# A change to a kernel

A Trainium2 kernel in Tile for eight cores. Each change is traced through the code before it is run; then its result is given, and at the end why.

## The inputs

From the reference program:

~~~python
kernel_name = 'mk_macaron_d1_jaxref_r8_813a41'
~~~

The reference program's inputs, by name, type and shape, before any split over the cores:

~~~text
L0_attn_x: bfloat16 [16, 512, 128]
L0_attn_Wq: bfloat16 [128, 128]
L0_attn_bq: bfloat16 [128]
L0_attn_Wk: bfloat16 [128, 128]
L0_attn_bk: bfloat16 [128]
L0_attn_Wv: bfloat16 [128, 128]
L0_attn_bv: bfloat16 [128]
L0_attn_Wo: bfloat16 [128, 128]
L0_attn_bo: bfloat16 [128]
L0_attn_head_mask: bfloat16 [16]
L0_ffn_gate_w: bfloat16 [8, 128]
L0_ffn_w_gate: bfloat16 [8, 128, 176]
L0_ffn_w_up: bfloat16 [8, 128, 176]
L0_ffn_w_down: bfloat16 [8, 176, 128]
L0_ffn_sw_gate: bfloat16 [128, 352]
L0_ffn_sw_up: bfloat16 [128, 352]
L0_ffn_sw_down: bfloat16 [352, 128]
~~~

## The kernel

This version passes the check below.

~~~python
import concourse.bass as bass
import concourse.tile as tile
from concourse import mybir
from concourse.masks import make_identity
BF = mybir.dt.bfloat16
HF = mybir.dt.float16
F32 = mybir.dt.float32
ACT = mybir.ActivationFunctionType
OP = mybir.AluOpType
AX = mybir.AxisListType
ET = mybir.EngineType
NB = 2
T = 512
NT = 4
D = 128
E = 8
F = 176
NR = 11
NS = 3
SF = 352
NC = NR + NS
Q = 256
SCALE = 8 ** -0.5
KAPPA = 7.1
RC_MIN, RC_MAX = 1e-34, 1e28
CHUNKS = [NR, NR + 1, NR + 2] + list(range(NR))
def input_shard_spec():
    return {"L0_attn_x": (("core_a", "core_b", "hbm"), None, None)}
class K:
    pass
def run(gen):
    for _ in gen:
        pass
class Fill:
    def __init__(self, rate):
        self.rate, self.credit, self.now, self.chains, self.late = rate, 0.0, 0, [], []
    def flush(self):
        late, self.late = self.late, []
        for f in late:
            f()
    def add(self, gen, front=False, want=None):
        c = K()
        c.gen, c.last = gen, self.now if want is None else self.now - 9
        c.want = next(gen, None) if want is None else want
        if c.want is not None:
            self.chains.insert(0, c) if front else self.chains.append(c)
    def step(self):
        self.now += 1
        self.heavy = 0
        self.credit = min(self.credit + self.rate, max(2.0, self.rate))
        bank = False
        for c in list(self.chains):
            while c.want is not None:
                flags, wait = c.want
                if self.now - c.last < wait or ("a" in flags and bank) or ("h" in flags and self.credit < 1.0):
                    break
                bank = bank or "a" in flags
                if "h" in flags:
                    self.credit -= 1.0
                    self.heavy += 1
                c.last = self.now
                c.want = next(c.gen, None)
            if c.want is None:
                self.chains.remove(c)
    def drain(self):
        while self.chains:
            self.flush()
            self.step()
        self.flush()
def load_weights(s):
    nc, tc, ins, cp = s.nc, s.tc, s.ins, s.const
    s.xin = [cp.tile([128, NT, D], BF, name=f"xin{b}") for b in range(NB)]
    def load_x(b):
        nc.sync.dma_start(out=s.xin[b][:], in_=ins["L0_attn_x"][b].rearrange("(p t) d -> p t d", t=NT))
    def load(eng, name, shape, src, dt=BF):
        t = cp.tile(shape, dt, name=name)
        eng.dma_start(out=t[:], in_=src)
        return t
    load_x(0)
    s.gw = load(nc.scalar, "gw", [E, D], ins["L0_ffn_gate_w"][:, :])
    s.swg = cp.tile([128, NS * 128], BF, name="swg")
    s.swu = cp.tile([128, NS * 128], BF, name="swu")
    s.swd = cp.tile([128, NS, D], BF, name="swd")
    nc.scalar.dma_start(out=s.swg[:, 0:SF], in_=ins["L0_ffn_sw_gate"][:, :])
    nc.sync.dma_start(out=s.swu[:, 0:SF], in_=ins["L0_ffn_sw_up"][:, :])
    s.wg = load(nc.scalar, "wg", [128, E, F], ins["L0_ffn_w_gate"].rearrange("e d f -> d e f"))
    s.wu = load(nc.sync, "wu", [128, E, F], ins["L0_ffn_w_up"].rearrange("e d f -> d e f"))
    s.raw = {n: load(nc.sync, "raw" + n, [128, 128], ins["L0_attn_" + n][:, :]) for n in ("Wk", "Wq", "Wv", "Wo")}
    s.wd = load(nc.sync, "wd", [128, NR, D], ins["L0_ffn_w_down"].rearrange("e (r j) d -> (e r) j d", j=NR))
    nc.sync.dma_start(out=s.swd[:, 0:2, :], in_=ins["L0_ffn_sw_down"][0:256, :].rearrange("(c p) d -> p c d", p=128))
    nc.sync.dma_start(out=s.swd[0:96, 2, :], in_=ins["L0_ffn_sw_down"][256:352, :])
    s.bpad = {}
    for n in ("bk", "bq"):
        s.bpad[n] = cp.tile([128, 4], BF, name=n + "_pad")
        nc.vector.memset(s.bpad[n][:], 1.0 if n == "bk" else 0.0)
        nc.sync.dma_start(out=s.bpad[n][0:128:4, :], in_=ins["L0_attn_" + n].rearrange("(g i) -> i g", g=4))
    load_x(1)
    def col(name, n):
        return load(nc.sync, name + "_c", [n, 1], ins["L0_attn_" + name].rearrange("(p o) -> p o", o=1))
    s.bq_b, s.bk_b, s.bv_b = col("bq", 128), col("bk", 128), col("bv", 128)
    s.hm_b = col("head_mask", 16)
    s.bo_b = load(nc.sync, "bo_r", [1, 128], ins["L0_attn_bo"].rearrange("(o d) -> o d", o=1))
    s.identh = cp.tile([128, 128], HF, name="identh")
    make_identity(nc, s.identh[:])
    s.ident = cp.tile([128, 128], BF, name="ident")
    nc.vector.tensor_copy(s.ident[:], s.identh[:])
    s.mhalf = cp.tile([128, NT], F32, name="mhalf")
    nc.vector.memset(s.mhalf[:], -0.5)
    s.tb = cp.tile([128, E], F32, name="tb")
    for e in range(E):
        nc.vector.memset(s.tb[:, e:e + 1], -1e-5 * e)
    s.onesq = cp.tile([128, 128], BF, name="onesq")
    nc.vector.memset(s.onesq[:], 1.0)
    s.zero = cp.tile([128, T], BF, name="zero")
    nc.vector.memset(s.zero[:], 0.0)
    nc.vector.memset(s.swg[:, SF:], 0.0)
    nc.vector.memset(s.swu[:, SF:], 0.0)
    nc.vector.memset(s.swd[96:128, 2, :], 0.0)
    s.kp = [cp.tile([128, 4, T], HF, name=f"kp{b}") for b in range(NB)]
    s.qp = [cp.tile([128, 4, T], HF, name=f"qp{b}") for b in range(NB)]
    s.vp = [cp.tile([128, NT, 16, 32], HF, name=f"vp{b}") for b in range(NB)]
    nc.vector.memset(s.vp[0][:], 0.0)
    nc.vector.memset(s.vp[0][:, :, :, 8:9], 1.0)
    nc.gpsimd.memset(s.kp[1][:], 1.0)
    warm(s, 9)
    ps = s.acc([128, 512], BF, "wT_ps")
    nc.tensor.transpose(ps[:, 0:E], s.gw[:], s.ident[0:E, 0:E])
    s.gwT = cp.tile([128, E], BF, name="gwT")
    nc.vector.tensor_copy(s.gwT[:], ps[:, 0:E])
def warm(s, n):
    sp = s.sp.tile([128, 2, T], F32, name="sp")
    for i in range(n):
        s.nc.tensor.matmul(sp[:, i % 2, :], s.onesq[:], s.zero[:], start=True, stop=True)
def clear_pads(s):
    nc, cp = s.nc, s.const
    s.wpad = {}
    for n in ("Wk", "Wq"):
        s.wpad[n] = cp.tile([128, 4, 32, 4], BF, name="pad" + n)
        nc.gpsimd.memset(s.wpad[n][:], 0.0)
    s.selh = cp.tile([16, 128], BF, name="selh")
    nc.gpsimd.memset(s.selh[:], 1.0)
    nc.gpsimd.affine_select(out=s.selh[:], in_=s.selh[:], pattern=[[1, 128]], compare_op=OP.is_ge,
                            fill=0.0, base=0, channel_multiplier=-8)
    nc.gpsimd.affine_select(out=s.selh[:], in_=s.selh[:], pattern=[[-1, 128]], compare_op=OP.is_ge,
                            fill=0.0, base=7, channel_multiplier=8)
    s.wsq = cp.tile([128, 2, 128], BF, name="wsq")
    for i, n in enumerate(("Wk", "Wq")):
        nc.gpsimd.tensor_tensor(s.wsq[:, i, :], s.raw[n][:], s.raw[n][:], OP.mult)
def attn_weights(s):
    nc, cp, raw = s.nc, s.const, s.raw
    ps = s.acc([128, 4, 128], BF, "wT_ps")
    for i, n in enumerate(("Wk", "Wq", "Wv", "Wo")):
        nc.tensor.transpose(ps[:, i, :], raw[n][:], s.ident[:])
    wall = cp.tile([128, 4, 128], BF, name="wall")
    nc.scalar.copy(wall[:], ps[:])
    s.wT = {n: wall[:, i, :] for i, n in enumerate(("Wk", "Wq", "Wv", "Wo"))}
    for n in ("Wk", "Wq"):
        nc.gpsimd.tensor_copy(s.wpad[n][:, :, :, 0], s.wT[n].rearrange("p (g i) -> p g i", g=4))
    yield
    pw = s.acc([128, 512], F32, "ws_ps")
    nc.tensor.matmul(pw[:, 0:256], s.onesq[:], s.wsq[:].rearrange("p a b -> p (a b)"), start=True, stop=True)
    w2 = cp.tile([128, 2], F32, name="w2")
    nc.vector.tensor_reduce(w2[:], pw[:, 0:256].rearrange("p (a b) -> p a b", a=2), AX.X, OP.add)
    pr = cp.tile([128, 1], F32, name="w2p")
    nc.vector.tensor_scalar(pr[:], w2[:, 0:1], w2[:, 1:2], None, OP.mult)
    sh = cp.tile([128, 1], F32, name="shf")
    nc.gpsimd.tensor_tensor(sh[:], pr[:], s.mhalf[:, 0:1], OP.pow)
    yield
    yield
    pm = s.acc([128, 512], F32, "wm_ps")
    nc.tensor.matmul(pm[:, 0:1], s.selh[:], s.hm_b[:], start=True, stop=True)
    hm = cp.tile([128, 1], F32, name="hm")
    nc.vector.tensor_copy(hm[:], pm[:, 0:1])
    s.woT = cp.tile([128, 128], BF, name="woT")
    nc.vector.tensor_scalar(s.woT[:], s.wT["Wo"], hm[:], None, OP.mult)
    yield
    shift = cp.tile([128, 1], F32, name="shift")
    nc.vector.tensor_scalar(shift[:], sh[:], pr[:], -KAPPA / 128 / SCALE, OP.mult, OP.mult)
    row = cp.tile([128, 1], F32, name="shrow")
    nc.vector.tensor_reduce(row[:], s.ident[:, 1:128:32], AX.X, OP.add)
    s.col = cp.tile([128, 1], F32, name="shcol")
    nc.vector.tensor_scalar(s.col[:], row[:], shift[:], None, OP.mult)
    s.bias = {}
    for n, t, c in (("bkp", s.bpad["bk"], 4), ("bqp", s.bpad["bq"], 4), ("bk", s.bk_b, 1), ("bq", s.bq_b, 1)):
        s.bias[n] = cp.tile([128, c], F32, name=n + "_f")
        if n == "bqp":
            nc.vector.tensor_scalar(s.bias[n][:], t[:], s.col[:], None, OP.add)
        else:
            nc.vector.tensor_copy(s.bias[n][:], t[:])
    bvr = cp.tile([128, 128], BF, name="bvr")
    nc.vector.tensor_copy(bvr[:], s.bv_b[:].to_broadcast([128, 128]))
    yield
    pb = s.acc([128, 512], F32, "wb_ps")
    nc.tensor.matmul(pb[:, 0:128], bvr[:], s.woT[:], start=True, stop=False)
    nc.tensor.matmul(pb[:, 0:128], s.onesq[0:1, :], s.bo_b[:], start=False, stop=True)
    s.bfin = cp.tile([128, 128], F32, name="bfin")
    nc.vector.tensor_copy(s.bfin[:], pb[:, 0:128])
    yield
def norm_pair(s, x, t0, xn):
    nc = s.nc
    st = s.work.tile([128, 2, 6], F32, name="ln_st")
    mv = s.work.tile([128, 2, 2], F32, name="ln_mv")
    rs = s.work.tile([128, 2], F32, name="ln_rs")
    for t in range(2):
        nc.vector.bn_stats(st[:, t, :], x[:, t0 + t, :])
    for t in range(2):
        nc.vector.bn_aggr(mv[:, t, :], st[:, t, :])
    nc.vector.tensor_scalar(rs[:], mv[:, :, 1], 1e-5, None, OP.add)
    p = nc.gpsimd.tensor_tensor(rs[:], rs[:], s.mhalf[:, 0:2], OP.pow)
    def apply():
        for t in range(2):
            nc.vector.tensor_scalar(xn[:, t0 + t, :], x[:, t0 + t, :], mv[:, t, 0:1], rs[:, t:t + 1],
                                    OP.subtract, OP.mult)
    return p, apply
def layernorm(s, x, nt):
    xn = s.work.tile([128, NT, D], HF, name="ln_xn")
    parts = [norm_pair(s, x, t0, xn) for t0 in range(0, nt, 2)]
    for _, apply in parts:
        apply()
    return xn, parts[-1][0]
def flip(s, xn, nt, out):
    nc = s.nc
    ps = s.acc([128, NT, 128], HF, "tr_ps")
    for t in range(nt):
        nc.tensor.transpose(ps[:, t, :], xn[:, t, :], s.identh[:])
    nc.vector.tensor_copy(out, ps[:, 0:nt, :].rearrange("p a b -> p (a b)"))
def logits(s, xT, nt):
    nc = s.nc
    sh = [128, nt, E]
    def tl(name, shape, dt=F32):
        return s.work.tile([128, NT] + shape, dt, name=name)[:, 0:nt]
    pl = s.acc([128, NT, E], F32, "rt_ps")[:, 0:nt]
    for t in range(nt):
        nc.tensor.matmul(pl[:, t, :], xT[:, 128 * t:128 * t + 128], s.gwT[:], start=True, stop=True)
    lg = tl("rt_lg", [E])
    nc.vector.tensor_tensor(lg, pl, s.tb[:].unsqueeze(1).to_broadcast(sh), OP.add)
    top = tl("rt_top", [8])
    for t in range(nt):
        nc.vector.max(top[:, t, :], lg[:, t, :])
    dl = tl("rt_dl", [E])
    nc.vector.tensor_tensor(dl, lg, top[:, :, 0:1].to_broadcast(sh), OP.subtract)
    mk = tl("rt_mk", [E])
    nc.vector.tensor_tensor(mk, lg, top[:, :, 1:2].to_broadcast(sh), OP.is_ge)
    return dl, mk
def combine(s, dl, mk, nt):
    nc = s.nc
    sh = [128, nt, E]
    def tl(name, shape, dt=F32):
        return s.work.tile([128, NT] + shape, dt, name=name)[:, 0:nt]
    ex = tl("rt_ex", [E])
    nc.scalar.activation(ex, dl, ACT.Exp)
    em = tl("rt_em", [E])
    nc.vector.tensor_tensor(em, ex, mk, OP.mult)
    s12 = tl("rt_s12", [])
    nc.vector.tensor_reduce(s12, em, AX.X, OP.add)
    z = tl("rt_z", [])
    nc.vector.tensor_reduce(z, ex, AX.X, OP.add)
    dn = tl("rt_dn", [])
    nc.vector.scalar_tensor_tensor(dn, z, 1e-20, s12, OP.mult, OP.add)
    rc = tl("rt_rc", [])
    nc.vector.reciprocal(rc, dn)
    cw = tl("rt_cw", [E])
    nc.vector.scalar_tensor_tensor(cw, em, 2.5, rc.unsqueeze(2).to_broadcast(sh), OP.mult, OP.mult)
    cr = tl("rt_cr", [E, 16], HF)
    nc.gpsimd.tensor_copy(cr, cw.unsqueeze(3).to_broadcast([128, nt, E, 16]))
    return cr
def spread(s, cr, nt, tl, eng):
    nc = s.nc
    pc = tl
    for t in range(nt):
        nc.tensor.matmul(pc[:, 128 * t:128 * t + 128], cr[:, t].rearrange("p e r -> p (e r)"), s.identh[:],
                         start=True, stop=True)
    cb = s.work.tile([128, T], HF, name="rt_cb")
    eng(cb[:, 0:128 * nt], pc[:, 0:128 * nt])
    return cb
def gate_up(s, c, xT, pg, pu):
    nc = s.nc
    wgv = s.wg[:].rearrange("d e (r j) -> d j (e r)", j=NR)
    wuv = s.wu[:].rearrange("d e (r j) -> d j (e r)", j=NR)
    lg = wgv[:, c] if c < NR else s.swg[:, 128 * (c - NR):128 * (c - NR) + 128]
    lu = wuv[:, c] if c < NR else s.swu[:, 128 * (c - NR):128 * (c - NR) + 128]
    nc.tensor.matmul(pg, lg, xT, start=True, stop=True)
    nc.tensor.matmul(pu, lu, xT, start=True, stop=True)
def down(s, h, t, py):
    nc = s.nc
    for k, c in enumerate(CHUNKS):
        lw = s.wd[:, c, :] if c < NR else s.swd[:, c - NR, :]
        nc.tensor.matmul(py, h[:, c, 128 * t:128 * t + 128], lw, start=k == 0, stop=k == NC - 1)
def ffn_fill(s, x, out):
    nc, w = s.nc, s.work
    n = 256
    yield "l", 0
    xn, _ = layernorm(s, x, 2)
    yield "a", 4
    xT = w.tile([128, n], HF, name="ffn_xT")
    flip(s, xn, 2, xT[:])
    yield "a", 2
    dl, mk = logits(s, xT, 2)
    yield "l", 3
    cr = combine(s, dl, mk, 2)
    h = s.hid.tile([128, NC, n], HF, name="ffn_h")
    cb = None
    held = []
    for k, c in enumerate(CHUNKS):
        if k == 5:
            yield "l", 1
            cb = spread(s, cr, 2, s.gu.tile([128, T], F32, name="gu"), nc.vector.tensor_copy)
        yield "h", 0
        gu = s.gu.tile([128, 2, n], F32, name="gu")
        gate_up(s, c, xT[:], gu[:, 0], gu[:, 1])
        def rest(c=c, gu=gu, cb=cb):
            th = w.tile([128, n], HF, name="ffn_th", bufs=3)
            nc.scalar.activation(th[:], gu[:, 0], ACT.Tanh, scale=0.5)
            a = w.tile([128, n], HF, name="ffn_a", bufs=3)
            nc.vector.scalar_tensor_tensor(a[:], th[:], 1.0, gu[:, 0], OP.add, OP.mult)
            nc.vector.tensor_tensor(h[:, c], a[:], gu[:, 1], OP.mult)
            if c < NR:
                held.append(c)
            if cb is not None:
                for c2 in held:
                    nc.gpsimd.tensor_tensor(h[:, c2], h[:, c2], cb[:, 0:n], OP.mult)
                held.clear()
        s.fill.late.append(rest)
    for t in range(2):
        yield "h", 3 - 2 * t
        py = s.gu.tile([128, 2, n], F32, name="gu")
        down(s, h, t, py[:, 0, 0:D])
        nc.vector.scalar_tensor_tensor(out[:, t, :], py[:, 0, 0:D], 0.25, x[:, t, :], OP.mult, OP.add)
def ffn_wide(s, x, out, nt, first):
    nc, w = s.nc, s.work
    n = 128 * nt
    per = T // n
    xn, p = layernorm(s, x, nt)
    if first:
        with s.tc.issue_after(p.ins):
            clear_pads(s)
    xTt = w.tile([128, T], HF, name="ffw_xT")
    xT = xTt[:, 0:n]
    flip(s, xn, nt, xT)
    dl, mk = logits(s, xT, nt)
    h = s.hid.tile([128, NC, n], HF, name=f"ffw_h{nt}", bufs=1)
    groups = [CHUNKS[i:i + per] for i in range(0, NC, per)]
    if per == 2:
        groups = [[11, 12], [13]] + [[2 * i, 2 * i + 1] for i in range(5)] + [[10]]
    ps = {}
    def mm(gi):
        g = groups[gi]
        m = len(g) * n
        if gi % 3 == 2:
            pg, pu = (s.gu.tile([128, T], F32, name="gu")[:, 0:m] for _ in range(2))
        else:
            pt = s.sp.tile([128, 2, T], F32, name="sp")
            pg, pu = pt[:, 0, 0:m], pt[:, 1, 0:m]
        for k, c in enumerate(g):
            gate_up(s, c, xT, pg[:, k * n:(k + 1) * n], pu[:, k * n:(k + 1) * n])
        ps[gi] = pg, pu
    for gi in range(3):
        mm(gi)
    cr = cb = None
    held = []
    for gi, g in enumerate(groups):
        m = len(g) * n
        pg, pu = ps.pop(gi)
        a = w.tile([128, T], HF, name="ffw_a", bufs=3)
        c0 = g[0]
        hv = h[:, c0:c0 + len(g), :]
        av, uv = (v.rearrange("p (k n) -> p k n", n=n) for v in (a[:, 0:m], pu))
        if gi == 0:
            th = w.tile([128, T], HF, name="ffw_th", bufs=3)
            nc.scalar.activation(th[:, 0:m], pg, ACT.Tanh, scale=0.5)
            nc.vector.scalar_tensor_tensor(a[:, 0:m], th[:, 0:m], 1.0, pg, OP.add, OP.mult)
            nc.vector.scalar_tensor_tensor(hv, av, 0.5, uv, OP.mult, OP.mult)
        else:
            if gi == 1:
                cr = combine(s, dl, mk, nt)
            nc.scalar.activation(a[:, 0:m], pg, ACT.Silu)
            if gi % 2 == 0:
                us = w.tile([128, T], HF, name="ffw_u", bufs=3)
                nc.scalar.copy(us[:, 0:m], pu)
                uv = us[:, 0:m].rearrange("p (k n) -> p k n", n=n)
            nc.vector.tensor_tensor(hv, av, uv, OP.mult)
        if gi + 3 < len(groups):
            mm(gi + 3)
        if gi == 4:
            cb = spread(s, cr, nt, s.acc([128, T], F32, "rc_ps"), nc.scalar.copy)
        if c0 < NR:
            held.append((gi, hv, len(g)))
        if cb is not None:
            for i, hv2, lg in held:
                eng = nc.vector if i % 3 == 1 or i > len(groups) - 5 else nc.gpsimd
                eng.tensor_tensor(hv2, hv2, cb[:, 0:n].unsqueeze(1).to_broadcast([128, lg, n]), OP.mult)
            held = []
        yield
    for t in range(nt):
        py = s.sp.tile([128, 2, T], F32, name="sp")
        down(s, h, t, py[:, 0, 0:D])
        nc.vector.scalar_tensor_tensor(out[:, t, :], py[:, 0, 0:D], 0.5, x[:, t, :], OP.mult, OP.add)
        yield
def residual(s, b, x):
    s.nc.gpsimd.tensor_tensor(s.xb[b][:], x, s.bfin[:].unsqueeze(1).to_broadcast([128, NT, D]), OP.add)
def values(s, b, xT):
    nc = s.nc
    pv = s.acc([128, NT, 128], F32, "v_ps")
    for t in range(NT):
        nc.tensor.matmul(pv[:, t, :], xT[:, 128 * t:128 * t + 128], s.wT["Wv"], start=True, stop=True)
    nc.vector.tensor_copy(s.vp[b][:, :, :, 0:8], pv[:].rearrange("p t (h d) -> p t h d", d=8))
def qkv_first(s, xT):
    nc = s.nc
    def group(g):
        pk = s.gu.tile([128, T], F32, name="gu")
        nc.tensor.matmul(pk[:], s.wpad["Wk"][:, g].rearrange("p i o -> p (i o)"), xT[:], start=True, stop=True)
        pq = s.gu.tile([128, T], F32, name="gu")
        nc.tensor.matmul(pq[:], s.wpad["Wq"][:, g].rearrange("p i o -> p (i o)"), xT[:], start=True, stop=True)
        def rest():
            nc.scalar.activation(s.kp[0][:, g, :], pk[:], ACT.Identity, bias=s.bias["bkp"][:, g:g + 1])
            nc.vector.tensor_scalar(s.qp[0][:, g, :], pq[:], s.bias["bqp"][:, g:g + 1], None, OP.add)
        return rest
    group(0)()
    yield "a", 1
    values(s, 0, xT)
    for g in range(1, 4):
        yield "l", 1
        s.fill.late.append(group(g))
def settle(s, x):
    nc = s.nc
    qf = s.qp[1][:].rearrange("p g t -> p (g t)")
    for i in range(4):
        yield "l", 3
        nc.gpsimd.tensor_copy(qf[:, T * i:T * i + T], s.col[:].to_broadcast([128, T]))
    yield "l", 3
    nc.gpsimd.memset(s.vp[1][:, 0:2], 0.0)
    yield "l", 3
    nc.gpsimd.memset(s.vp[1][:, 2:4], 0.0)
    nc.gpsimd.memset(s.vp[1][:, :, :, 8:9], 1.0)
    residual(s, 0, x)
def qkv_second(s, b, half, x):
    nc, w = s.nc, s.work
    cols = slice(256 * half, 256 * half + 256)
    xs = x[:, 2 * half:2 * half + 2, :]
    yield "l", 0
    xn, _ = layernorm(s, xs, 2)
    yield "a", 3
    xT = w.tile([128, 256], HF, name="at_xT2")
    flip(s, xn, 2, xT[:])
    yield "h", 2
    gu = s.gu.tile([128, 2, 256], F32, name="gu")
    kq = w.tile([128, 2, 256], HF, name="at_kq")
    for i, n in enumerate("kq"):
        nc.tensor.matmul(gu[:, i, :], s.wT["W" + n], xT[:], start=True, stop=True)
    for i, n in enumerate("kq"):
        nc.vector.tensor_scalar(kq[:, i, :], gu[:, i, :], s.bias["b" + n][:], None, OP.add)
    for g in range(4):
        for i, pad in enumerate((s.kp[b], s.qp[b])):
            nc.sync.dma_start(out=pad[0:128:4, g, cols], in_=kq[32 * g:32 * g + 32, i, :])
    yield "a", 1
    pv = s.acc([128, 2, 128], F32, "v_ps")
    for t in range(2):
        nc.tensor.matmul(pv[:, t, :], xT[:, 128 * t:128 * t + 128], s.wT["Wv"], start=True, stop=True)
    nc.vector.tensor_copy(s.vp[b][:, 2 * half:2 * half + 2, :, 0:8], pv[:].rearrange("p t (h d) -> p t h d", d=8))
    s.loaded.add((b, half))
    yield "l", 2
    nc.gpsimd.tensor_tensor(s.xb[b][:, 2 * half:2 * half + 2, :], xs,
                            s.bfin[:].unsqueeze(1).to_broadcast([128, 2, D]), OP.add)
def head_out(s, b, qh, g, og, at):
    nc = s.nc
    yield "a", 2
    pt2 = s.acc([128, 2, 4, 32], BF, "tr_ps")
    for t in range(2):
        nc.tensor.transpose(pt2[:, t].rearrange("p j r -> p (j r)"), og[:, 128 * t:128 * t + 128], s.ident[:])
    rc = s.rcs[b][qh][:, g]
    nc.vector.reciprocal(rc, pt2[:, :, :, 8])
    nc.vector.tensor_tensor(at[:].rearrange("p t (g j d) -> p g t j d", g=4, d=8)[:, g],
                            pt2[:, :, :, 0:8], rc.unsqueeze(3).to_broadcast([128, 2, 4, 8]), OP.mult)
def project(s, b, qh, at, out):
    nc = s.nc
    yield "a", 2
    pa = s.acc([128, 2, 128], HF, "tr_ps")
    for t in range(2):
        nc.tensor.transpose(pa[:, t, :], at[:, t, :], s.identh[:])
    aT = s.work.tile([128, Q], HF, name="at_aT")
    nc.vector.tensor_copy(aT[:], pa[:].rearrange("p a b -> p (a b)"))
    yield "a", 2
    pw = s.acc([128, 2, 128], F32, "wo_ps")
    for t in range(2):
        nc.tensor.matmul(pw[:, t, :], aT[:, 128 * t:128 * t + 128], s.woT[:], start=True, stop=True)
    nc.vector.tensor_tensor(out, pw[:], s.xb[b][:, 2 * qh:2 * qh + 2, :], OP.add)
def chain(*gens):
    for g in gens:
        yield from g
def call(f, *args):
    yield "l", 0
    f(*args)
def attend(s, fill, x2, ready):
    nc = s.nc
    tiles = [(b, qh, g, kp2, jp) for b in range(NB) for qh in range(2) for g in range(4)
             for kp2 in range(2) for jp in range(2)]
    sps, pts = {}, {}
    st = K()
    def qk(i):
        b, qh, g, kp2, jp = tiles[i]
        qs = slice(Q * qh, Q * qh + Q)
        assert b == 0 or {(b, 0), (b, 1)} <= s.loaded, i
        sp = s.sp.tile([128, 2, 2, Q], F32, name="sp")
        for k in range(2):
            ks = slice(128 * (2 * kp2 + k), 128 * (2 * kp2 + k) + 128)
            for jj in range(2):
                r = 32 * (2 * jp + jj)
                nc.tensor.matmul(sp[:, jj, k, :], s.kp[b][r:r + 32, g, ks], s.qp[b][r:r + 32, g, qs],
                                 start=True, stop=True)
        sps[i] = sp
    def ex(i):
        pts[i] = s.pp.tile([128, 2, 2, Q], BF, name="pt")
        nc.scalar.activation(pts[i][:], sps.pop(i)[:], ACT.Exp, scale=SCALE)
    def keep():
        for _ in range(max(0, 3 - 2 * fill.heavy)):
            nc.tensor.matmul(st.po[:], s.onesq[:], s.zero[:, 0:Q], start=False, stop=False)
    def pv(i):
        b, qh, g, kp2, jp = tiles[i]
        if kp2 == 0:
            st.po = s.po.tile([128, Q], F32, name="po")
            if g == 0:
                st.at = s.work.tile([128, 2, 128], HF, name="at_at")
        if kp2 == 1:
            keep()
        for k in range(2):
            kt = 2 * kp2 + k
            for j in range(4):
                nc.tensor.matmul(st.po[32 * j:32 * j + 32, :], s.vp[b][:, kt, 4 * g + j, :],
                                 pts[i - 1 + j // 2][:, j % 2, k, :], start=kt == 0, stop=kt == NT - 1)
        pts.pop(i)
        pts.pop(i - 1)
        if kp2 == 1:
            og = s.work.tile([128, Q], BF, name="at_og")
            nc.vector.tensor_copy(og[:], st.po[:])
            c = head_out(s, b, qh, g, og, st.at)
            if g == 3:
                c = chain(c, project(s, b, qh, st.at, x2[b][qh][:]), ready(b, qh))
            fill.add(c, front=g < 3)
    qk(0)
    for i in range(len(tiles)):
        if i + 1 < len(tiles):
            qk(i + 1)
        fill.flush()
        ex(i)
        if i >= 2 and i % 2 == 0:
            pv(i - 1)
        elif i % 4 == 3:
            keep()
        fill.step()
    pv(len(tiles) - 1)
def extremes(s, b, qh):
    i = 2 * b + qh
    r = s.rcs[b][qh][:].rearrange("p g t j -> p (g t j)")
    s.nc.vector.tensor_reduce(s.ext[:, 0, i:i + 1], r, AX.X, OP.max)
    s.nc.vector.tensor_reduce(s.ext[:, 1, i:i + 1], r, AX.X, OP.min)
def shift_flag(s):
    nc, tc = s.nc, s.tc
    w = s.work
    ext = s.ext
    bad = w.tile([128, 8], BF, name="fl_bad")
    nc.vector.tensor_scalar(bad[:, 0:4], ext[:, 0, :], RC_MAX, None, OP.is_gt)
    nc.vector.tensor_scalar(bad[:, 4:8], ext[:, 1, :], RC_MIN, None, OP.is_lt)
    ps = s.acc([128, 8], F32, "fl_ps")
    nc.tensor.matmul(ps[:], s.onesq[:], bad[:], start=True, stop=True)
    mine = s.state.tile([128, 8], BF, name="fl_mine")
    nc.vector.tensor_copy(mine[:], ps[:])
    every = s.state.tile([128, 8, 8], BF, name="fl_every")
    with tc.collective(replica_groups=[list(range(8))], shared_outs=[every[:]], sems=1) as cc:
        (recv,) = cc.sems
        inc = cc.remote_dma_broadcast_einops(every[:], mine[:], remote_sem=recv, repeat="R p f -> S p R f")
        cc.wait_inc(recv, inc, acquire=[every[:]])
    tot = w.tile([1, 1], F32, name="fl_tot")
    nc.vector.tensor_reduce(tot[:], every[0:1].rearrange("p r f -> p (r f)"), AX.X, OP.max)
    cnt = s.state.tile([1, 1], mybir.dt.int32, name="fl_cnt")
    nc.vector.tensor_copy(cnt[:], tot[:])
    s.cnt = cnt
def attention_max(s, b, qh, out):
    nc = s.nc
    w = s.work
    kp, qp, vp = s.kp[b], s.qp[b], s.vp[b]
    at = w.tile([128, 2, 128], HF, name="at_at")
    for t in range(2):
        q0 = Q * qh + 128 * t
        for hd in range(16):
            g, r = hd // 4, 32 * (hd % 4)
            sp = s.sp.tile([128, T], F32, name="sp")
            nc.tensor.matmul(sp[:], qp[r:r + 32, g, q0:q0 + 128], kp[r:r + 32, g, :], start=True, stop=True)
            mx = w.tile([128, 1], F32, name="am_mx")
            nc.vector.tensor_reduce(mx[:], sp[:], AX.X, OP.max)
            ng = w.tile([128, 1], F32, name="am_ng")
            nc.vector.tensor_scalar(ng[:], mx[:], -SCALE, None, OP.mult)
            p = w.tile([128, T], BF, name="am_p")
            den = w.tile([128, 1], F32, name="am_den")
            nc.scalar.activation(p[:], sp[:], ACT.Exp, bias=ng[:], scale=SCALE, accum_out=den[:])
            tp = s.acc([128, NT, 128], BF, "tr_ps")
            for kt in range(NT):
                nc.tensor.transpose(tp[:, kt, :], p[:, 128 * kt:128 * kt + 128], s.ident[:])
            pT = w.tile([128, NT, 128], BF, name="am_pT")
            nc.vector.tensor_copy(pT[:], tp[:])
            po = s.po.tile([128, 8], F32, name="po")
            for kt in range(NT):
                nc.tensor.matmul(po[:], pT[:, kt, :], vp[:, kt, hd, 0:8], start=kt == 0, stop=kt == NT - 1)
            rc = w.tile([128, 1], F32, name="am_rc")
            nc.vector.reciprocal(rc[:], den[:])
            nc.vector.tensor_scalar(at[:, t, 8 * hd:8 * hd + 8], po[:], rc[:], None, OP.mult)
    run(project(s, b, qh, at, out))
def send(s, b, qh):
    nc, tc = s.nc, s.tc
    ev = s.state.tile([128, 8, 2 * D], BF, name=f"ev_{b}_{qh}")
    with tc.collective(replica_groups=[list(range(8))], shared_outs=[ev[:]], sems=1) as cc:
        (recv,) = cc.sems
        inc = cc.remote_dma_broadcast_einops(
            ev[:], s.x3[b][qh][:].rearrange("p t d -> p (t d)"), remote_sem=recv, repeat="R p f -> S p R f")
        cc.wait_inc(recv, inc, acquire=[ev[:]])
    ov = s.outs[0].rearrange("(r b) (p h t) d -> b h p r (t d)", b=NB, h=2, t=2)
    nc.sync.dma_start(out=ov[b, qh], in_=ev[:])
def kernel(tc, ins, outs):
    nc = tc.nc
    s = K()
    s.nc, s.tc, s.ins, s.outs = nc, tc, ins, outs
    s.loaded = set()
    with (
        tc.sbuf_pool(name="const", bufs=1) as const,
        tc.sbuf_pool(name="state", bufs=1) as state,
        tc.sbuf_pool(name="work", bufs=3) as work,
        tc.sbuf_pool(name="hid", bufs=3) as hid,
        tc.sbuf_pool(name="pp", bufs=5) as pp,
        tc.psum_pool(name="spool", bufs=2) as sp,
        tc.psum_pool(name="gupool", bufs=2) as gu,
        tc.psum_pool(name="popool", bufs=1) as po,
        tc.psum_pool(name="accpool", bufs=1) as accp,
    ):
        s.const, s.state, s.work, s.hid, s.pp, s.sp, s.gu, s.po = const, state, work, hid, pp, sp, gu, po
        def acc(shape, dt, name):
            return accp.tile(shape, dt, name=name, tag="acc")
        s.acc = acc
        load_weights(s)
        x1 = [state.tile([128, NT, D], F32, name=f"x1_{b}") for b in range(NB)]
        s.rcs = [[state.tile([128, 4, 2, 4], F32, name=f"rc_{b}_{q}") for q in range(2)] for b in range(NB)]
        s.xb = [state.tile([128, NT, D], F32, name=f"xb_{b}") for b in range(NB)]
        x2 = [[state.tile([128, 2, D], F32, name=f"x2_{b}_{q}") for q in range(2)] for b in range(NB)]
        s.x3 = [[state.tile([128, 2, D], BF, name=f"x3_{b}_{q}") for q in range(2)] for b in range(NB)]
        s.ext = state.tile([128, 2, 4], F32, name="fl_ext")
        def ffn1(b, half):
            sl = slice(2 * half, 2 * half + 2)
            return ffn_fill(s, s.xin[b][:, sl, :], x1[b][:, sl, :])
        def ffn2(b, q):
            return chain(ffn_fill(s, x2[b][q][:], s.x3[b][q][:]), call(send, s, b, q))
        halves = [ffn1(1, half) for half in range(2)]
        wants = [next(h) for h in halves]
        s.fill = fill = Fill(2.0)
        def half_done(half):
            if half:
                fill.rate = 1.0
            fill.add(qkv_second(s, 1, half, x1[1][:]), front=True)
        with tc.manual_schedule(engines={ET.PE, ET.Activation, ET.DVE}):
            wide = ffn_wide(s, s.xin[0][:], x1[0][:], NT, True)
            prep = attn_weights(s)
            for gi in range(NC):
                next(wide)
                if gi in (0, 5, 6, 7, 8, 9, 10):
                    next(prep, None)
                if gi in (9, 11, 12):
                    wants[0] = next(halves[0])
            run(prep)
            fill.add(chain(halves[0], call(half_done, 0)), want=wants[0])
            fill.add(chain(halves[1], call(half_done, 1)), want=wants[1])
            fill.step()
            xn = work.tile([128, NT, D], HF, name="ln_xn")
            parts = []
            for t in range(NT):
                next(wide)
                if t % 2:
                    parts.append(norm_pair(s, x1[0], t - 1, xn)[1])
            parts[0]()
            fill.flush()
            fill.step()
            warm(s, 3)
            parts[1]()
            fill.flush()
            fill.step()
            warm(s, 3)
            xT = work.tile([128, T], HF, name="at_xT")
            flip(s, xn, NT, xT[:])
            fill.flush()
            first = qkv_first(s, xT)
            first_wants = next(first)
            warm(s, 2)
        with tc.manual_schedule(engines={ET.PE, ET.Activation}):
            fill.add(first, front=True, want=first_wants)
            fill.add(settle(s, x1[0][:]))
            def ready(b, qh):
                c = call(extremes, s, b, qh)
                return chain(c, ffn2(b, qh)) if (b, qh) != (1, 1) else iter(())
            attend(s, fill, x2, ready)
            fill.drain()
        with tc.manual_schedule(engines={ET.Activation}):
            for k, _ in enumerate(ffn_wide(s, x2[1][1][:], s.x3[1][1][:], 2, False)):
                if k == 2:
                    extremes(s, 1, 1)
                    shift_flag(s)
        send(s, 1, 1)
        bad = nc.values_load(s.cnt[:], min_val=0, max_val=128)
        with tc.If(bad > 0):
            for b in range(NB):
                for q in range(2):
                    attention_max(s, b, q, x2[b][q][:])
                    s.fill = Fill(1.0)
                    s.fill.add(ffn2(b, q))
                    s.fill.drain()
~~~

## The check

Each version is built for the chip and then run in the instruction-level simulator with its race detector on. The run must end, and the outputs must be finite and agree with the reference within bounds. A version can fail by a data race, a semaphore race, a deadlock, NaN or inf, wrong values, a read of memory that it has not written, or a refusal by the build. The simulator fills memory that was never written with NaN and refuses most reads of bytes that still belong to an earlier tile. Tile gives a tile its slot at its first write; tiles of one tag take their slots in the order in which the code first writes them, while other ready work may be reordered; a deadlock over slots is found when the kernel is built.

## Change 1, to the kernel above

~~~diff
--- before.py
+++ after.py
@@ -128,9 +128,9 @@
     s.gwT = cp.tile([128, E], BF, name="gwT")
     nc.vector.tensor_copy(s.gwT[:], ps[:, 0:E])
 def warm(s, n):
-    sp = s.sp.tile([128, 2, T], F32, name="sp")
-    for i in range(n):
-        s.nc.tensor.matmul(sp[:, i % 2, :], s.onesq[:], s.zero[:], start=True, stop=True)
+    po = s.po.tile([128, T], F32, name="po")
+    for _ in range(n):
+        s.nc.tensor.matmul(po[:], s.onesq[:], s.zero[:], start=True, stop=True)
 def clear_pads(s):
     nc, cp = s.nc, s.const
     s.wpad = {}
@@ -146,56 +146,60 @@
     s.wsq = cp.tile([128, 2, 128], BF, name="wsq")
     for i, n in enumerate(("Wk", "Wq")):
         nc.gpsimd.tensor_tensor(s.wsq[:, i, :], s.raw[n][:], s.raw[n][:], OP.mult)
+    nc.gpsimd.memset(s.vp[1][:], 0.0)
+    nc.gpsimd.memset(s.vp[1][:, :, :, 8:9], 1.0)
 def attn_weights(s):
     nc, cp, raw = s.nc, s.const, s.raw
     ps = s.acc([128, 4, 128], BF, "wT_ps")
     for i, n in enumerate(("Wk", "Wq", "Wv", "Wo")):
         nc.tensor.transpose(ps[:, i, :], raw[n][:], s.ident[:])
+    yield
     wall = cp.tile([128, 4, 128], BF, name="wall")
-    nc.scalar.copy(wall[:], ps[:])
+    nc.vector.tensor_copy(wall[:], ps[:])
     s.wT = {n: wall[:, i, :] for i, n in enumerate(("Wk", "Wq", "Wv", "Wo"))}
     for n in ("Wk", "Wq"):
         nc.gpsimd.tensor_copy(s.wpad[n][:, :, :, 0], s.wT[n].rearrange("p (g i) -> p g i", g=4))
     yield
     pw = s.acc([128, 512], F32, "ws_ps")
     nc.tensor.matmul(pw[:, 0:256], s.onesq[:], s.wsq[:].rearrange("p a b -> p (a b)"), start=True, stop=True)
+    yield
     w2 = cp.tile([128, 2], F32, name="w2")
     nc.vector.tensor_reduce(w2[:], pw[:, 0:256].rearrange("p (a b) -> p a b", a=2), AX.X, OP.add)
     pr = cp.tile([128, 1], F32, name="w2p")
     nc.vector.tensor_scalar(pr[:], w2[:, 0:1], w2[:, 1:2], None, OP.mult)
     sh = cp.tile([128, 1], F32, name="shf")
     nc.gpsimd.tensor_tensor(sh[:], pr[:], s.mhalf[:, 0:1], OP.pow)
+    row = cp.tile([128, 1], F32, name="shrow")
+    nc.vector.tensor_reduce(row[:], s.ident[:, 1:128:32], AX.X, OP.add)
+    s.bias = {}
+    for n, t, c in (("bkp", s.bpad["bk"], 4), ("bk", s.bk_b, 1), ("bq", s.bq_b, 1)):
+        s.bias[n] = cp.tile([128, c], F32, name=n + "_f")
+        nc.vector.tensor_copy(s.bias[n][:], t[:])
     yield
+    shift = cp.tile([128, 1], F32, name="shift")
+    nc.vector.tensor_scalar(shift[:], sh[:], pr[:], -KAPPA / 128 / SCALE, OP.mult, OP.mult)
+    s.col = cp.tile([128, 1], F32, name="shcol")
+    nc.vector.tensor_scalar(s.col[:], row[:], shift[:], None, OP.mult)
+    s.bvr = cp.tile([128, 128], BF, name="bvr")
+    nc.vector.tensor_copy(s.bvr[:], s.bv_b[:].to_broadcast([128, 128]))
+    s.bias["bqp"] = cp.tile([128, 4], F32, name="bqp_f")
+    nc.vector.tensor_scalar(s.bias["bqp"][:], s.bpad["bq"][:], s.col[:], None, OP.add)
     yield
+def out_weights(s):
+    nc, cp = s.nc, s.const
+    yield "a", 2
     pm = s.acc([128, 512], F32, "wm_ps")
     nc.tensor.matmul(pm[:, 0:1], s.selh[:], s.hm_b[:], start=True, stop=True)
     hm = cp.tile([128, 1], F32, name="hm")
     nc.vector.tensor_copy(hm[:], pm[:, 0:1])
     s.woT = cp.tile([128, 128], BF, name="woT")
     nc.vector.tensor_scalar(s.woT[:], s.wT["Wo"], hm[:], None, OP.mult)
-    yield
-    shift = cp.tile([128, 1], F32, name="shift")
-    nc.vector.tensor_scalar(shift[:], sh[:], pr[:], -KAPPA / 128 / SCALE, OP.mult, OP.mult)
-    row = cp.tile([128, 1], F32, name="shrow")
-    nc.vector.tensor_reduce(row[:], s.ident[:, 1:128:32], AX.X, OP.add)
-    s.col = cp.tile([128, 1], F32, name="shcol")
-    nc.vector.tensor_scalar(s.col[:], row[:], shift[:], None, OP.mult)
-    s.bias = {}
-    for n, t, c in (("bkp", s.bpad["bk"], 4), ("bqp", s.bpad["bq"], 4), ("bk", s.bk_b, 1), ("bq", s.bq_b, 1)):
-        s.bias[n] = cp.tile([128, c], F32, name=n + "_f")
-        if n == "bqp":
-            nc.vector.tensor_scalar(s.bias[n][:], t[:], s.col[:], None, OP.add)
-        else:
-            nc.vector.tensor_copy(s.bias[n][:], t[:])
-    bvr = cp.tile([128, 128], BF, name="bvr")
-    nc.vector.tensor_copy(bvr[:], s.bv_b[:].to_broadcast([128, 128]))
-    yield
+    yield "a", 2
     pb = s.acc([128, 512], F32, "wb_ps")
-    nc.tensor.matmul(pb[:, 0:128], bvr[:], s.woT[:], start=True, stop=False)
+    nc.tensor.matmul(pb[:, 0:128], s.bvr[:], s.woT[:], start=True, stop=False)
     nc.tensor.matmul(pb[:, 0:128], s.onesq[0:1, :], s.bo_b[:], start=False, stop=True)
     s.bfin = cp.tile([128, 128], F32, name="bfin")
     nc.vector.tensor_copy(s.bfin[:], pb[:, 0:128])
-    yield
 def norm_pair(s, x, t0, xn):
     nc = s.nc
     st = s.work.tile([128, 2, 6], F32, name="ln_st")
@@ -264,15 +268,13 @@
     cr = tl("rt_cr", [E, 16], HF)
     nc.gpsimd.tensor_copy(cr, cw.unsqueeze(3).to_broadcast([128, nt, E, 16]))
     return cr
-def spread(s, cr, nt, tl, eng):
-    nc = s.nc
-    pc = tl
+def spread(s, cr, nt):
+    nc = s.nc
+    pc = s.acc([128, T], F32, "rc_ps")
     for t in range(nt):
         nc.tensor.matmul(pc[:, 128 * t:128 * t + 128], cr[:, t].rearrange("p e r -> p (e r)"), s.identh[:],
                          start=True, stop=True)
-    cb = s.work.tile([128, T], HF, name="rt_cb")
-    eng(cb[:, 0:128 * nt], pc[:, 0:128 * nt])
-    return cb
+    return pc
 def gate_up(s, c, xT, pg, pu):
     nc = s.nc
     wgv = s.wg[:].rearrange("d e (r j) -> d j (e r)", j=NR)
@@ -303,8 +305,9 @@
     held = []
     for k, c in enumerate(CHUNKS):
         if k == 5:
-            yield "l", 1
-            cb = spread(s, cr, 2, s.gu.tile([128, T], F32, name="gu"), nc.vector.tensor_copy)
+            yield "a", 1
+            cb = w.tile([128, n], HF, name="ffn_cb")
+            nc.vector.tensor_copy(cb[:], spread(s, cr, 2)[:, 0:n])
         yield "h", 0
         gu = s.gu.tile([128, 2, n], F32, name="gu")
         gate_up(s, c, xT[:], gu[:, 0], gu[:, 1])
@@ -356,7 +359,9 @@
         ps[gi] = pg, pu
     for gi in range(3):
         mm(gi)
-    cr = cb = None
+    if first:
+        warm(s, 3)
+    cr = cb = pc = None
     held = []
     for gi, g in enumerate(groups):
         m = len(g) * n
@@ -370,19 +375,21 @@
             nc.scalar.activation(th[:, 0:m], pg, ACT.Tanh, scale=0.5)
             nc.vector.scalar_tensor_tensor(a[:, 0:m], th[:, 0:m], 1.0, pg, OP.add, OP.mult)
             nc.vector.scalar_tensor_tensor(hv, av, 0.5, uv, OP.mult, OP.mult)
+            cr = combine(s, dl, mk, nt)
         else:
-            if gi == 1:
-                cr = combine(s, dl, mk, nt)
             nc.scalar.activation(a[:, 0:m], pg, ACT.Silu)
             if gi % 2 == 0:
                 us = w.tile([128, T], HF, name="ffw_u", bufs=3)
                 nc.scalar.copy(us[:, 0:m], pu)
                 uv = us[:, 0:m].rearrange("p (k n) -> p k n", n=n)
             nc.vector.tensor_tensor(hv, av, uv, OP.mult)
+        if gi == 3:
+            pc = spread(s, cr, nt)
+        if gi == 4:
+            cb = w.tile([128, T], HF, name="rt_cb")
+            nc.scalar.copy(cb[:, 0:n], pc[:, 0:n])
         if gi + 3 < len(groups):
             mm(gi + 3)
-        if gi == 4:
-            cb = spread(s, cr, nt, s.acc([128, T], F32, "rc_ps"), nc.scalar.copy)
         if c0 < NR:
             held.append((gi, hv, len(g)))
         if cb is not None:
@@ -421,18 +428,13 @@
     for g in range(1, 4):
         yield "l", 1
         s.fill.late.append(group(g))
-def settle(s, x):
+def settle(s):
     nc = s.nc
     qf = s.qp[1][:].rearrange("p g t -> p (g t)")
     for i in range(4):
-        yield "l", 3
+        yield "l", 1
         nc.gpsimd.tensor_copy(qf[:, T * i:T * i + T], s.col[:].to_broadcast([128, T]))
-    yield "l", 3
-    nc.gpsimd.memset(s.vp[1][:, 0:2], 0.0)
-    yield "l", 3
-    nc.gpsimd.memset(s.vp[1][:, 2:4], 0.0)
-    nc.gpsimd.memset(s.vp[1][:, :, :, 8:9], 1.0)
-    residual(s, 0, x)
+    s.loaded.add("pads")
 def qkv_second(s, b, half, x):
     nc, w = s.nc, s.work
     cols = slice(256 * half, 256 * half + 256)
@@ -449,6 +451,7 @@
         nc.tensor.matmul(gu[:, i, :], s.wT["W" + n], xT[:], start=True, stop=True)
     for i, n in enumerate("kq"):
         nc.vector.tensor_scalar(kq[:, i, :], gu[:, i, :], s.bias["b" + n][:], None, OP.add)
+    assert "pads" in s.loaded
     for g in range(4):
         for i, pad in enumerate((s.kp[b], s.qp[b])):
             nc.sync.dma_start(out=pad[0:128:4, g, cols], in_=kq[32 * g:32 * g + 32, i, :])
@@ -653,14 +656,14 @@
             if half:
                 fill.rate = 1.0
             fill.add(qkv_second(s, 1, half, x1[1][:]), front=True)
-        with tc.manual_schedule(engines={ET.PE, ET.Activation, ET.DVE}):
+        with tc.manual_schedule(engines={ET.PE, ET.Activation, ET.DVE, ET.Pool}):
             wide = ffn_wide(s, s.xin[0][:], x1[0][:], NT, True)
             prep = attn_weights(s)
             for gi in range(NC):
                 next(wide)
-                if gi in (0, 5, 6, 7, 8, 9, 10):
+                if gi in (0, 1, 5, 6, 7):
                     next(prep, None)
-                if gi in (9, 11, 12):
+                if gi in (8, 10, 11):
                     wants[0] = next(halves[0])
             run(prep)
             fill.add(chain(halves[0], call(half_done, 0)), want=wants[0])
@@ -686,9 +689,10 @@
             first = qkv_first(s, xT)
             first_wants = next(first)
             warm(s, 2)
-        with tc.manual_schedule(engines={ET.PE, ET.Activation}):
+        with tc.manual_schedule(engines={ET.PE, ET.Activation, ET.DVE, ET.Pool}):
             fill.add(first, front=True, want=first_wants)
-            fill.add(settle(s, x1[0][:]))
+            fill.add(settle(s))
+            fill.add(chain(out_weights(s), call(residual, s, 0, x1[0][:])))
             def ready(b, qh):
                 c = call(extremes, s, b, qh)
                 return chain(c, ffn2(b, qh)) if (b, qh) != (1, 1) else iter(())
~~~

### Trace

1. Diff hunk by hunk.
 - `warm`: tile moves from tag `sp` to tag `po`, [128, 512] F32.
 - `clear_pads`: gains two Pool memsets of `s.vp[1]`.
 - `attn_weights`: two more yields, `wall` copied by DVE, bias work reordered; ends without `woT` and `bfin`.
 - `out_weights`: new chain, two `acc` tiles, writes `s.woT` and `s.bfin`.
 - `spread`: writes an `acc` tile and returns it.
 - `ffn_fill`: spread is flagged "a" and copied to `ffn_cb`.
 - `ffn_wide`: `warm(s, 3)`, combine at gi 0, spread at gi 3, copy at gi 4.
 - `settle`: waits of 1, no memsets, adds "pads" to `s.loaded`; `qkv_second` asserts it.
 - Schedules: Pool becomes manual in the first block; DVE and Pool become manual in the attention block. Prep trips become (0, 1, 5, 6, 7), half trips (8, 10, 11).

2. Does the `po` tile fit? 512 F32 is 2 KiB, one bank. `spool` takes 2x2 banks, `gupool` 2, `popool` 1, `accpool` 1: 8 banks, as the PSUM page gives. The warm tile is only written by PE, so the next `po` tile follows on the same queue. `st.po` starts afresh with `start=kt == 0` in each quadrant. Closed.

3. `vp[1]` memsets: who else writes these bytes? `qkv_second` writes columns 0:8 with DVE much later, and Tile orders the two writes. Pool touches SBUF only. Closed by the memsets standing in `clear_pads`, before every other use.

4. `acc` in the first block has one slot. gi 0: `wT_ps` transposes; gi 1: its DVE copy; gi 3: `rc_ps`; gi 4: ACT copy, emitted before `mm(7)`; gi 5: `ws_ps`; gi 6: its reduce; gi 10: flip; gi 11: logits. Each reader is emitted before the next first write. `cr` is made at gi 0, before gi 3. In the second wide call `shift_flag` runs after gi 2 and reads its tile at once. Closed.

5. Names: `s.bias["bqp"]` and `s.col` are set in the fifth prep step (gi 7), before `qkv_first` and `settle`. `s.bvr` likewise. `s.selh` comes from `clear_pads`. The remaining names `woT`, `bfin` and "pads" need the step count of `Fill`.

6. Run `Fill` with rate 2.0.
 - Step 1: half 0 wants ("l", 3) with last -9, so combine runs, then chunks k=0 and 1 use both credits. Half 1 runs its layernorm and wants ("a", 4), last 1.
 - Step 2: chunks k=2, 3. Half 1: 1 < 4.
 - Step 3: chunk k=4, then half 0 wants ("a", 1), 0 < 1. Half 1: 2 < 4.
 - Then `first` is inserted in front with ("a", 1), last -6; `settle` and `out_weights` are appended with last 3. List: first, half 0, half 1, settle, out.
 - Step 4 (i=0): `first` runs `values`, bank is True; half 0 is blocked; settle copies 0.
 - Step 5 (i=1): `first` runs `group(1)`; half 0 runs spread (bank True) and chunks k=5, 6; half 1 has 4 >= 4 but the bank is taken.
 - Step 6 (i=2): `first` runs `group(2)`; half 0 runs chunks k=7, 8; half 1 has 5 >= 4 and bank False, so it flips.
 - Step 7 (i=3): `group(3)`, chunks k=9, 10, settle copies 3 and adds "pads"; out runs its `pm` part.

7. The assertion: half 0 still owes chunks after step 7, then `"h", 3`, before `qkv_second` is added. "pads" is in the set by step 7. Closed by `s.loaded.add("pads")`. `out_weights` is blocked at step 9 by the first `head_out` and finishes at step 10; the first `project` comes after pv(15) at i=16. Its names are present in time.

8. Now the `gu` slots under a manual DVE. `gupool` has `bufs=2`. Step 5 first writes pk1 (A), pq1 (B), c5 (A), c6 (B). c6 needs pq1 read by the DVE `tensor_scalar` in `rest`, which is emitted at the next `fill.flush()`. What precedes it on DVE in that step? Only the `ffn_cb` copy, whose spread matmuls stand ahead of c5 on PE. Both queues advance, and step 5 is harmless.

9. Step 6 in emission order.
 - PE: `group(2)` pk2 (A), pq2 (B); chunk k=7 into A; chunk k=8 into B; then half 1's flip, `nc.tensor.transpose(ps[:, t, :], xn[:, t, :], s.identh[:])`.
 - DVE: flip's `nc.vector.tensor_copy(out, ...)`.
 - Then i=3: qk(4) on PE, then flush with the rest of `group(2)`: ACT reads pk2, DVE reads pq2 in `nc.vector.tensor_scalar(s.qp[0][:, g, :], pq[:], ...)`.

 Chunk k=7 takes A once ACT has read pk2; ACT does not wait on this step's DVE work, so that one goes. Chunk k=8 takes B only after DVE has read pq2.

10. Question: can DVE reach that read? The block is now `engines={ET.PE, ET.Activation, ET.DVE, ET.Pool}`, so DVE keeps code order, and the flip copy stands ahead of the `pq2` read. The flip copy needs the transposes. On PE, also manual, the transposes stand behind chunk k=8. So: chunk k=8 waits for slot B, B waits for the DVE read of pq2, that read stands behind the flip copy, the copy waits for the transposes, and the transposes stand behind chunk k=8. The cycle closes. Before the change DVE was free in this block, and a ready read of a `gu` tile could pass the flip copy.

11. Could a different slot serve chunk k=8? A is held by c7, whose reader is in the same later flush, behind `group(2)`'s rest. So no. Step 7 has the same shape: `group(3)`, chunks k=9 and 10, then the `pm` matmul with the DVE `hm` copy ahead of the flush.

12. Weighing: names, banks, `acc` order and the new assertion hold. The cycle of step 10 follows from fixed code order on two manual queues and a two-slot tag, so it is met on every schedule, and at build time, before any value is computed. The forecast is a deadlock over the `gu` slots at step 6 of the fill.

Verdict before the run: it deadlocks (chance of passing: 5 in 100).

### Result

The version deadlocked.

~~~text
concourse.bass_interp.DeadlockException: Deadlock detected!
Tile gu_758 (needed by I-759, InstMatmult from kernel.py::284) is waiting for a slot of tag 'gu' (without tag= or offset=, a tile's tag is its name) of pool 'gupool' (bufs=2); all of that tag's slots are held by gu_753, gu_755.
If the tiles on a line above must be live at the same time, raise bufs= for their tag or give some of them another tag.
Core 0, ins I-760, InstMatmult from kernel.py::285 deadlocked waiting for instruction I-759, InstMatmult from kernel.py::284 to start in instruction I-760
Core 0, ins I-763, InstMatmult from kernel.py::229 deadlocked waiting for instruction I-760, InstMatmult from kernel.py::285 to start in instruction I-763
Core 0, ins I-764, InstMatmult from kernel.py::229 deadlocked waiting for instruction I-763, InstMatmult from kernel.py::229 to start in instruction I-764
Core 0, ins I-765, InstTensorCopy from kernel.py::230 deadlocked waiting for instruction I-763, InstMatmult from kernel.py::229 to complete in instruction I-765
Core 0, ins I-765, InstTensorCopy from kernel.py::230 deadlocked waiting for instruction I-764, InstMatmult from kernel.py::229 to complete in instruction I-765
Core 0, ins I-768, InstMatmult from kernel.py::511 deadlocked waiting for instruction I-764, InstMatmult from kernel.py::229 to start in instruction I-768
Core 0, ins I-769, InstMatmult from kernel.py::511 deadlocked waiting for instruction I-768, InstMatmult from kernel.py::511 to start in instruction I-769
Core 0, ins I-770, InstMatmult from kernel.py::511 deadlocked waiting for instruction I-769, InstMatmult from kernel.py::511 to start in instruction I-770
Core 0, ins I-771, InstMatmult from kernel.py::511 deadlocked waiting for instruction I-770, InstMatmult from concourse/kernel
~~~

## Trying a fix

Steps 9 and 10 found it: gu_758 is chunk k=8's tile, gu_753 and gu_755 are likely pq2 and chunk k=7; I-763 to I-765 are the flip. A repair can place group's reads ahead of that copy; calling `rest` at once keeps both manual queues.

~~~diff
--- before.py
+++ after.py
@@ -428,5 +428,5 @@
     for g in range(1, 4):
         yield "l", 1
-        s.fill.late.append(group(g))
+        group(g)()
 def settle(s):
     nc = s.nc
~~~

The reads of pk and pq now precede chunks k=7 and 8 and the flip, so at most the two chunks, bounded by the credit, await the next flush in two slots. Steps 5 and 7 gain the same order, including the hm copy. The ACT Identity follows ex(i) and, of this step's work, needs only earlier PE work. The remaining risk is a hidden fault later in the attention block, where DVE and Pool are newly manual, such as in the collectives; traced lifetimes show none. Chance of passing: 82 in 100.

The patched version passed the check.

The run confirms that reading pk and pq at emission cures the fault for the check, with DVE and Pool still manual; the patched version was not run on a chip. It gives up the one-step deferral of the three group reads, which the first kernel had already. No part of change 1 is lost. `Fill.step` could perhaps be mended instead, by counting a group's two `gu` tiles beside the chunks.

## Why change 1 failed

In a manual schedule an engine that `engines` lists keeps the written order. So a reader that must free a slot of `gupool` (`bufs=2`) for a later tile has to be emitted ahead of any instruction on its engine that waits for work behind that tile's first write.

The messages show the chain from chunk k=8 (I-759) to the flip copy (I-765). The printed part ends before the DVE read of `pq2`; that this read stands behind the copy follows from the emission order, and the patch that passed changes just that order.

The first kernel also opens four `gu` tiles in one step, at its fill step 5, before half 1's flip. There DVE was not manual, so the ready read of pq1 could pass the flip copy.

On a chip. The build stops while the instructions are being ordered, so no program exists and nothing reaches a chip.

The trace in hindsight. Steps 8 to 11 decided it, and they hold. The credit count of step 6 agrees with where the build stopped, and the stop did not come at the earlier group with k=5 and 6, as step 8 says. Step 1 is wrong on one count that the forecast does not use: `attn_weights` gains two yields but loses three, so it has five in place of six.

Step 11 named a second instance, `group(3)` with chunks k=9 and 10 ahead of the `pm` matmul and `hm` copy. The failing version never reached it, as ordering stopped first. The patched version lacks it as well, since all three groups of the loop go through the one changed line.

To carry over. When an engine is moved to a manual schedule, count against `bufs` the tiles of each tag that are open while their readers are not yet emitted, and check whether a deferred reader that frees a slot now stands behind an instruction that waits for PE work queued after the blocked tile.
